# A change to a kernel

A Trainium2 kernel in raw Bass. Each change is traced through the code before it is run; then its result is given, and at the end why.

## The inputs

From the reference program:

~~~python
kernel_name = 'mk_adaln_ffn_d2_seqx_r8_5d6784'
~~~

The reference program's inputs, by name, type and shape:

~~~text
x: float32 [128, 32, 512]
cond_128: float32 [128, 128]
fside_S_0: float32 [32]
L0_cond_W0: float32 [128, 128]
L0_cond_b0: float32 [128]
L0_cond_W1: float32 [128, 128]
L0_cond_b1: float32 [128]
L0_cond_W2: float32 [128, 8]
L0_cond_b2: float32 [8]
L0_cond_weight: float32 [8, 32, 32, 1]
L0_cond_bias_k: float32 [8, 32]
L0_ffn_W_up: float32 [512, 512]
L0_ffn_gate_w: float32 [4, 512]
L0_ffn_expert_bias: float32 [4]
L0_ffn_lora_A: float32 [4, 8, 512]
L0_ffn_lora_B: float32 [4, 512, 8]
L1_cond_weight: float32 [32, 8, 9]
L1_cond_c_weight: float32 [32, 128]
L1_ffn_W_base: float32 [512, 512]
L1_ffn_b_base: float32 [512]
L1_ffn_W_gate: float32 [8, 512]
L1_ffn_A: float32 [8, 16, 512]
L1_ffn_B: float32 [8, 512, 16]
~~~

## The kernel

This version passes the check below. Parts that the changes do not touch are left out, as marked.

~~~python
from contextlib import ExitStack
import concourse.bass as bass
from concourse import mybir
ALU = mybir.AluOpType
ACT = mybir.ActivationFunctionType
AX_X = mybir.AxisListType.X
F32 = mybir.dt.float32
F32R = mybir.dt.float32r
U32 = mybir.dt.uint32
P = 128
B = 128
C = 32
H = 512
SPT = P // C
NT = B // SPT
NQ = 4
NM = H // NQ
KC = H // P
E0, R0 = 4, 8
Z0 = E0 * R0
E1, R1 = 8, 16
KATT = 8
TAPS = 9
GROUPS = 4
GC = C // GROUPS
NP = 8
NB = H // NP
PADB = NB + 1
GP = 2
CG = C // GP
WIN = 2 * NP
PADT = TAPS + 2 * (NP - 1)
HALF = H // 2
L0W = H + Z0 + E0
L1W = HALF + P + E1
XQ = 16 * SPT
EARLY = 4 * P
SOON = 5
REST = 3
LOWEST = -3.4028234663852886e38
def adaln_ffn(nc, x, cond, fside, W0, b0, W1, b1, W2, b2, wmix, bias_k, w_up, gate_w,
# ... lines 42 to 44 left out
    rows_dram = nc.dram_tensor("agg_rows", [B * C], F32, kind="Internal").ap()
    mix_dram = nc.dram_tensor("agg_mix", [B, C * C], F32, kind="Internal").ap()
    with ExitStack() as ctx:
        def sb(name, shape, dt=F32):
            return ctx.enter_context(nc.sbuf_tensor(name, shape, dt))
        def sem(name):
            return ctx.enter_context(nc.semaphore(name))
        def bank(name, banks=1):
            return ctx.enter_context(nc.psum_tensor(name, [P, banks, 512], F32))
        ps_mix, ps_conv, ps_turn, ps_ct = (bank(n) for n in ("ps_mix", "ps_conv", "ps_turn", "ps_ct"))
        ps_up, ps_base = bank("ps_up", 2), bank("ps_base", 2)
        cond_s, W0_s, W1_s = sb("cond_s", [P, P]), sb("W0_s", [P, P]), sb("W1_s", [P, P])
        W2_s, b0_s, b1_s = sb("W2_s", [P, KATT]), sb("b0_s", [P, 1]), sb("b1_s", [P, 1])
        b2_s, fside_s = sb("b2_s", [P, KATT]), sb("fside_s", [P, GP])
        biask_s, wctx_s = sb("biask_s", [KATT, C]), sb("wctx_s", [C, P])
        wmix_s, wconv_s = sb("wmix_s", [C, KATT, C]), sb("wconv_s", [C, GC * TAPS])
        ebias_s, bbase_s = sb("ebias_s", [P, E0]), sb("bbase_s", [P, H])
        wup_raw, wbase_raw = sb("wup_raw", [P, NQ, H]), sb("wbase_raw", [P, KC, H])
        ga_raw, a1_raw, g1_raw = sb("ga_raw", [Z0 + E0, H]), sb("a1_raw", [P, H]), sb("g1_raw", [E1, H])
        lb_raw, b1m_raw = sb("lb_raw", [P, E0, NQ, R0]), sb("b1m_raw", [P, E1, NQ, R1])
        ident = sb("ident", [P, P])
        quad = sb("quad", [P, SPT])
        lane4 = sb("lane4", [P, SPT])
        tile_of = sb("tile_of", [P, NT])
        group_of, parity_of = sb("group_of", [C, GROUPS]), sb("parity_of", [C, GP])
        iota8, iota_e = sb("iota8", [P, E1]), sb("iota_e", [P, E0, R0])
        condT, wctxT = sb("condT", [P, P]), sb("wctxT", [P, GP, NP, CG])
        h1T, h2T = sb("h1T", [P, P]), sb("h2T", [P, P])
        lg, mx, negm = sb("lg", [P, KATT]), sb("mx", [P, 1]), sb("negm", [P, 1])
        ex, exsum, exrec = sb("ex", [P, KATT]), sb("exsum", [P, 1]), sb("exrec", [P, 1])
        att, attT = sb("att", [P, KATT]), sb("attT", [KATT, P])
        att_spread = sb("att_spread", [P, NT, KATT])
        agg_b = sb("agg_b", [P, C])
        biasT = sb("biasT", [P, GP, B])
        att_b = sb("att_b", [P, NT, KATT])
        wmix_t = sb("wmix_t", [P, C, KATT])
        rows = sb("rows", [P, B * C])
        up_hi, up_lo = sb("up_hi", [P, KC, L0W], F32R), sb("up_lo", [P, KC, L0W], F32R)
        base_hi = sb("base_hi", [P, NQ, 2, L1W], F32R)
        base_lo = sb("base_lo", [P, NQ, 2, L1W], F32R)
        lb_w, lb_tmp = sb("lb_w", [3 * Z0, H], F32R), sb("lb_tmp", [3 * Z0, H], F32R)
        b1_hi, b1_lo = sb("b1_hi", [P, H], F32R), sb("b1_lo", [P, H], F32R)
        base_p, a1_p, g1_p = sb("base_p", [P, KC, H]), sb("a1_p", [P, H]), sb("g1_p", [E1, H])
        taps = sb("taps", [C, GC, PADT])
        taps_q = sb("taps_q", [C, WIN, GP, GC, NP])
        conv_hi, conv_lo = sb("conv_hi", [P, GP, 2, P], F32R), sb("conv_lo", [P, GP, 2, P], F32R)
        wmix_rep = sb("wmix_rep", [C, KATT, SPT, C])
        lane_rep = sb("lane_rep", [P, SPT, C])
        lb_rep = sb("lb_rep", [P, NQ, 3, E0, R0])
        b1m_t = sb("b1m_t", [P, NQ, E1, R1])
        xt = sb("xt", [P, 2, H])
        prod, gsum = sb("prod", [P, C, KATT]), sb("gsum", [P, C])
        mix_w = sb("mix_w", [P, SPT, C])
        wk_s, mix_b = sb("wk_s", [KATT, C * C]), sb("mix_b", [B, C, C])
        mix_all = sb("mix_all", [P, NT, P])
        xtp = sb("xtp", [P, 2, H])
        beat = sb("beat", [P, 1])
        y32, y_hi, y_lo = sb("y32", [P, KC, P]), sb("y_hi", [P, KC, P], F32R), sb("y_lo", [P, KC, P], F32R)
        gl0, m80, ix0 = sb("gl0", [P, 8]), sb("m80", [P, 8]), sb("ix0", [P, 8], U32)
        zm = sb("zm", [P, 3, Z0])
        zT = sb("zT", [3 * Z0, P], F32R)
        x1s = sb("x1s", [P, NP, PADB])
        x1b = sb("x1b", [P, 2, H])
        xq = sb("xq", [P, GP, SPT, PADB])
        xq_hi, xq_lo = sb("xq_hi", [P, GP, SPT, PADB], F32R), sb("xq_lo", [P, GP, SPT, PADB], F32R)
        c32, c_hi, c_lo = sb("c32", [P, GP, SPT * NB]), sb("c_hi", [P, NQ, P], F32R), sb("c_lo", [P, NQ, P], F32R)
        m81, ix1 = sb("m81", [P, 8]), sb("ix1", [P, 8], U32)
        e2, den, erec = sb("e2", [P, 1]), sb("den", [P, 1]), sb("erec", [P, 1])
        r1, route = sb("r1", [P, E1]), sb("route", [P, E1])
        hw = sb("hw", [P, E1, R1])
        hT_hi, hT_lo = sb("hT_hi", [P, P], F32R), sb("hT_lo", [P, P], F32R)
        ot = sb("ot", [P, 2, H])
        in_cond, in_mlp = sem("in_cond"), [sem(f"in_mlp{n}") for n in range(3)]
        in_mix, in_bias, in_ctx, in_conv = sem("in_mix"), sem("in_bias"), sem("in_ctx"), sem("in_conv")
        in_rows, in_b1 = sem("in_rows"), sem("in_b1")
        in_up, in_base = [sem("in_up0"), sem("in_up1")], [sem("in_base0"), sem("in_base1")]
        in_small0, in_a1, in_fside, in_gate = sem("in_small0"), sem("in_a1"), sem("in_fside"), sem("in_gate")
        x_in = [sem("x_in0"), sem("x_in1")]
        rows_out, rows_in = sem("rows_out"), [sem("rows_in0"), sem("rows_in_rest")]
        xq_in, stored = [sem("xq_in0"), sem("xq_in1")], [sem("stored0"), sem("stored1")]
        ident_zero, ident_ready, consts_ready = sem("ident_zero"), sem("ident_ready"), sem("consts_ready")
        wctx_turned, wctx_copied, table_loaded = sem("wctx_turned"), sem("wctx_copied"), sem("table_loaded")
        masks_ready, taps_zero, taps_ready = sem("masks_ready"), sem("taps_zero"), sem("taps_ready")
        cond_turned, cond_copied = sem("cond_turned"), sem("cond_copied")
        ctx_done = sem("ctx_done")
        mlp_done, gelu_done = sem("mlp_done"), sem("gelu_done")
        att_step, exp_done, att_turned = sem("att_step"), sem("exp_done"), sem("att_turned")
        attT_copied, spread_ready, aggb_done, attb_done = (sem("attT_copied"), sem("spread_ready"),
                                                           sem("aggb_done"), sem("attb_done"))
        aggb_ready, ctx_ready, attb_ready = sem("aggb_ready"), sem("ctx_ready"), sem("attb_ready")
        wmix_turned, wmix_ready, conv_turned, conv_ready = (sem("wmix_turned"), sem("wmix_ready"),
                                                            sem("conv_turned"), sem("conv_ready"))
        convhi_ready = sem("convhi_ready")
        wmix_copied, lane_copied, lb_copied, b1_copied = (sem("wmix_copied"), sem("lane_copied"),
                                                          sem("lb_copied"), sem("b1_copied"))
        fill_done, fill_hi, fill_lo = sem("fill_done"), sem("fill_hi"), sem("fill_lo")
        basep_ready, a1p_ready, g1p_ready = sem("basep_ready"), sem("a1p_ready"), sem("g1p_ready")
        prod_done, gsum_done, mixw_done = sem("prod_done"), sem("gsum_done"), sem("mixw_done")
        mix_done, y32_done, yhi_done, ylo_done = sem("mix_done"), sem("y32_done"), sem("yhi_done"), sem("ylo_done")
        up_done, gate0_step, z_ready, zt_done, zT_ready = (sem("up_done"), sem("gate0_step"), sem("z_ready"),
                                                           sem("zt_done"), sem("zT_ready"))
        upgate_done, basegate_done = sem("upgate_done"), sem("basegate_done")
        in_wk, mixb_done, mixb_ready, mixb_out, mix_in = (sem("in_wk"), sem("mixb_done"), sem("mixb_ready"),
                                                          sem("mixb_out"), sem("mix_in"))
        mix_zero, xtp_done = sem("mix_zero"), sem("xtp_done")
        lb_done, x1_done, x1b_done = sem("lb_done"), sem("x1_done"), sem("x1b_done")
        xqhi_done, xqlo_done, ct_done = sem("xqhi_done"), sem("xqlo_done"), sem("ct_done")
        conv_done, c32_done, chi_done, clo_done = sem("conv_done"), sem("c32_done"), sem("chi_done"), sem("clo_done")
        c32b_done = sem("c32b_done")
        base_done, gate1_step, m81_ready, e2_ready, hw_done = (sem("base_done"), sem("gate1_step"), sem("m81_ready"),
                                                               sem("e2_ready"), sem("hw_done"))
        zhi_done, slots_ready = sem("zhi_done"), sem("slots_ready")
        ht_done, hthi_done, htlo_done = sem("ht_done"), sem("hthi_done"), sem("htlo_done")
        delta_done, out_done = sem("delta_done"), sem("out_done")
        fills = []
        def up_columns(w, q):
            return w[:, :, 0:H].rearrange("p k (j q m) -> p q k j m", j=2, q=NQ)[:, q]
        for q in range(NQ):
            fills.append(((in_up[q * 2 // NQ], 32), [wup_raw[:, q, k * P:(k + 1) * P] for k in range(KC)], KC, NM,
                          up_columns(up_hi, q), up_columns(up_lo, q)))
        ga = [ga_raw[:, k * P:(k + 1) * P] for k in range(KC)]
        fills.append(((in_small0, 64), ga, KC, Z0 + E0, up_hi[:, :, H:L0W], up_lo[:, :, H:L0W]))
        LB_FILL = len(fills)
        fills.append(((lb_copied, 1), [lb_rep[:, q].rearrange("m a e r -> m (a e r)")
                                        for q in range(NQ)], NQ, NM, None, None))
        for k in range(KC):
            cols = slice(k * P, (k + 1) * P)
            fills.append(((basep_ready, KC), [base_p[:, dc, cols] for dc in range(KC)], KC, P,
                          base_hi[:, k, :, 0:HALF].rearrange("m j (k d) -> m j k d", k=2),
                          base_lo[:, k, :, 0:HALF].rearrange("m j (k d) -> m j k d", k=2)))
        fills.append(((a1p_ready, 1), [a1_p[:, k * P:(k + 1) * P] for k in range(KC)], KC, P,
                      base_hi[:, :, 0, HALF:HALF + P], base_lo[:, :, 0, HALF:HALF + P]))
        fills.append(((b1_copied, 1), [b1m_t[:, q].rearrange("m e r -> m (e r)") for q in range(NQ)], NQ, NM,
                      b1_hi[:].rearrange("p (m q) -> p q m", q=NQ), b1_lo[:].rearrange("p (m q) -> p q m", q=NQ)))
        fills.append(((g1p_ready, 1), [g1_p[:, k * P:(k + 1) * P] for k in range(KC)], KC, E1,
                      base_hi[:, :, 0, HALF + P:L1W], base_lo[:, :, 0, HALF + P:L1W]))
        NF = len(fills)
        NF1 = LB_FILL + 1
        NF2 = NF1 + KC
        bank_of = [ps_up[:, 0], ps_up[:, 1], ps_base[:, 0], ps_base[:, 1], ps_ct[:, 0], ps_turn[:, 0],
                   ps_base[:, 0], ps_base[:, 1], ps_ct[:, 0], ps_conv[:, 0],
                   ps_base[:, 0], ps_base[:, 1], ps_ct[:, 0]]
        bank_free = [None, None, None, None, (wmix_ready, 1), None,
                     (fill_lo, 3), (fill_lo, 4), (fill_lo, 5), (ctx_ready, 1),
                     (fill_lo, 7), (fill_lo, 8), (fill_lo, 9)]
        assert len(bank_of) == len(bank_free) == NF
        def fill_bank(n, parts=P):
            _, _, cnt, width, hi, _ = fills[n]
            v = bank_of[n][0:parts, 0:cnt * width].rearrange("p (k d) -> p k d", k=cnt)
            if n == LB_FILL or n < NQ:
                v = v.rearrange("p k (j m) -> p k j m", j=2)
            elif len(hi.shape) == 4:
                v = v.rearrange("p (j k) d -> p j k d", j=2)
            return v
        def lora_columns(w):
            return w.rearrange("p (j q m) -> p q j m", j=2, q=NQ)
        def once(tile):
            return not isinstance(tile, int) or 0 <= tile < NT
        def soon(tile):
            return isinstance(tile, int) and tile < SOON
        def after(eng, sem, count):
            if not isinstance(count, int) or count > 0:
                eng.wait_ge(sem, count)
        FIRST, LAST = 4, NT - 2
        STEPS = NT + 2
        def iterate(eng, body):
            for i in range(FIRST):
                body(i, i % 2)
            with eng.Fori(FIRST // 2, LAST // 2) as pair:
                body(pair * 2, 0)
                body(pair * 2 + 1, 1)
            for i in range(LAST, STEPS):
                body(i, i % 2)
        def pair_count(i, par, off):
            return (i + (off - (par + off) % 2)) * 8 + 16
        def chunk_major(c, gp):
            return c[:].rearrange("m k (b g o) -> m g b k o", b=SPT, g=GP)[:, gp]
        def turned(gp):
            return ps_ct[:, 0, gp * HALF:(gp + 1) * HALF].rearrange("m (b k o) -> m b k o", b=SPT, k=KC)
        def conv_columns(w):
            return w[:].rearrange("k g b (p o) -> k (b p) g o", p=NP)
        def conv_turns():
            return ps_mix[:, 0].rearrange("k (s g o) -> k s g o", s=WIN, g=GP)
        def columns_of(x):
            return x.rearrange("p (m j r) -> p j r m", j=2, r=NQ)
        def shifted(j):
            return x1s[:, NQ:NP, 0:NB] if j == 0 else x1s[:, 0:NQ, 1:PADB]
        ps_of = (ps_conv, ps_mix)
        def mix_columns(half):
            return mix_b[:, :, half * C // 2:(half + 1) * C // 2].rearrange("b i o -> b o i")
        def move_x(eng, gp, b):
            eng.dma_start(xq[:, gp, b], x1s[b * C + gp * CG:b * C + (gp + 1) * CG]).then_inc(xq_in[gp], 16)
        block = ctx.enter_context(nc.Block())
        @block.sync
        def _(sp):
            def load_x(t, par):
                sp.dma_start(xt[:, par], x_rows[bass.ds(t * P, P), :]).then_inc(x_in[par], 16)
            def load_base(half):
                k2 = slice(half * KC // 2, (half + 1) * KC // 2)
                sp.dma_start(wbase_raw[:, k2], w_base.rearrange("(k p) h -> p k h", p=P)[:, k2])\
                    .then_inc(in_base[half], 16)
# ... lines 246 to 276 left out
            def body(i, par):
                if once(i):
                    if not isinstance(i, int) or i + 2 < NT:
                        if isinstance(i, int) and i == 0:
                            sp.wait_ge(xtp_done, 1)
                        sp.wait_ge(ylo_done, i + 1)
                        load_x(i + 2, par)
                    sp.wait_ge(x1_done, 2 * (i + 1))
                    for gp in range(GP):
                        for b in range(SPT // 2 + gp):
                            move_x(sp, gp, b)
                if isinstance(i, int) and i < REST:
                    part = (B * C - EARLY) // REST
                    cols = slice(EARLY + i * part, B * C if i == REST - 1 else EARLY + (i + 1) * part)
                    sp.dma_start(rows[:, cols], rows_dram[cols].partition_broadcast(P)).then_inc(rows_in[1], 16)
                if isinstance(i, int) and i == 1:
                    sp.wait_ge(mixb_ready, 2)
                    sp.dma_start(mix_dram, mix_b[:].rearrange("b i o -> b (i o)")).then_inc(mixb_out, 16)
                if isinstance(i, int) and i in (2, 3):
                    if i == 2:
                        sp.wait_ge(mixb_out, 16)
                        sp.wait_ge(mix_zero, 1)
                    for s in range((i - 2) * SPT // 2, (i - 1) * SPT // 2):
                        rows_s = slice(s * C, (s + 1) * C)
                        sp.dma_start(mix_all[rows_s, :, rows_s],
                                     mix_dram.rearrange("(t s) (i o) -> s i t o", s=SPT, o=C)[s]).then_inc(mix_in, 16)
                if once(i - 2):
                    sp.wait_ge(out_done, (i - 1) * 2)
                    sp.dma_start(out_rows[bass.ds((i - 2) * P, P), :], ot[:, par]).then_inc(stored[par], 16)
            iterate(sp, body)
            for par in range(2):
                sp.wait_ge(stored[par], 16 * (NT // 2))
        @block.gpsimd
        def _(pool):
            pool.memset(ident[:], 0.0).then_inc(ident_zero, 1)
            pool.wait_ge(ident_zero, 1)
            pool.affine_select(out=ident[:], in_=ident[:], compare_op=ALU.not_equal, fill=1.0, base=0,
                               pattern=[[-1, P]], channel_multiplier=1).then_inc(ident_ready, 1)
            pool.dma_start(ga_raw[0:Z0], lora_a.rearrange("e r h -> (e r) h")).then_inc(in_small0, 16)
            pool.dma_start(ga_raw[Z0:Z0 + E0], gate_w).then_inc(in_small0, 16)
            for j in range(2):
                pool.dma_start(lb_raw[j * NB:(j + 1) * NB].rearrange("m e q r -> m e (q r)"),
                               lora_b.rearrange("e (m j q) r -> j m e (q r)", j=2, q=NQ)[j]).then_inc(in_small0, 16)
            pool.dma_start(wconv_s[:], wconv.rearrange("o i k -> o (i k)")).then_inc(in_conv, 16)
            pool.iota(iota8[:], [[1, E1]], base=0, channel_multiplier=0,
                      allow_small_or_imprecise_dtypes=True).then_inc(consts_ready, 1)
            pool.iota(iota_e[:], [[1, E0], [0, R0]], base=0, channel_multiplier=0,
                      allow_small_or_imprecise_dtypes=True).then_inc(consts_ready, 1)
            pool.memset(x1s[:], 0.0).then_inc(consts_ready, 1)
            pool.memset(mix_all[:], 0.0).then_inc(mix_zero, 1)
            def make_prod(t):
                after(pool, gsum_done, t * 2)
                pool.tensor_tensor(prod[:], wmix_t[:], att_b[:, bass.ds(t, 1), :].to_broadcast([P, C, KATT]),
                                   ALU.mult).then_inc(prod_done, 1)
            def order_x(t, par):
                pool.tensor_copy(xtp[:, par].rearrange("p (j r m) -> p j r m", j=2, r=NQ), columns_of(xt[:, par]))\
                    .then_inc(xtp_done, 1)
            pool.wait_ge(in_small0, 64)
            for n in range(3):
                cp = pool.tensor_copy(lb_rep[:, :, n], lb_raw[:].rearrange("m e q r -> m q e r"))
            cp.then_inc(lb_copied, 1)
            pool.wait_ge(attb_ready, 1)
            pool.wait_ge(wmix_ready, 1)
            make_prod(0)
            make_prod(1)
            pool.dma_start(b1m_raw[:].rearrange("m e q r -> m e (q r)"),
                           bb1.rearrange("e (m q) r -> m e (q r)", q=NQ)).then_inc(in_b1, 16)
            def order_rows(to, w, done):
                for half in range(2):
                    cols = slice(half * HALF, (half + 1) * HALF)
                    cp = pool.tensor_copy(to[:, cols].rearrange("d (a k m) -> d a k m", a=2, k=NQ),
                                          w[:, cols].rearrange("d (m k a) -> d a k m", a=2, k=NQ))
                cp.then_inc(done, 1)
            pool.wait_ge(in_base[0], 16)
            for dc in range(KC // 2):
                order_rows(base_p[:, dc], wbase_raw[:, dc], basep_ready)
            pool.wait_ge(y32_done, 1)
            pool.wait_ge(yhi_done, 1)
            pool.tensor_tensor(y_lo[:], y32[:], y_hi[:], ALU.subtract).then_inc(ylo_done, 1)
            pool.wait_ge(in_base[1], 16)
            for dc in range(KC // 2, KC):
                order_rows(base_p[:, dc], wbase_raw[:, dc], basep_ready)
            make_prod(2)
            pool.wait_ge(x_in[0], 16)
            order_x(0, 0)
            pool.wait_ge(in_a1, 16)
# ... lines 363 to 367 left out
            def body(i, par):
                if once(i - 1):
                    for gp in range(GP):
                        pool.wait_ge(xqhi_done, 2 * i - 1 + gp)
                        pool.wait_ge(xq_in[gp], i * XQ)
                        pool.tensor_tensor(xq_lo[:, gp], xq[:, gp], xq_hi[:, gp], ALU.subtract)\
                            .then_inc(xqlo_done, 1)
                    if isinstance(i, int) and i == 1:
                        pool.wait_ge(in_rows, 32)
                    if once(i + 1):
# ... lines 378 to 380 left out
                    for j in range(2):
                        pool.tensor_tensor(columns_of(x1b[:, 1 - par])[:, j], shifted(j), columns_of(bbase_s[:])[:, j],
                                           ALU.add).then_inc(x1b_done, 1)
                if isinstance(i, int) and i + 3 < SOON:
                    make_prod(i + 3)
                if once(i + 1):
                    if not once(i - 1):
                        pool.wait_ge(x_in[1 - par], 16)
                    order_x(i + 1, 1 - par)
                if once(i + 1):
                    pool.wait_ge(y32_done, i + 2)
                    pool.wait_ge(yhi_done, i + 2)
                    pool.tensor_tensor(y_lo[:], y32[:], y_hi[:], ALU.subtract).then_inc(ylo_done, 1)
            iterate(pool, body)
        @block.scalar
        def _(act):
            for half in range(2):
                q2 = slice(half * NQ // 2, (half + 1) * NQ // 2)
                act.dma_start(wup_raw[NB:P, q2], w_up.rearrange("(m j q) h -> j m q h", j=2, q=NQ)[1, :, q2])\
                    .then_inc(in_up[half], 16)
            act.wait_ge(ident_ready, 1)
            act.activation(h1T[:, 0:1], ident[:, 0:1], ACT.Gelu).then_inc(table_loaded, 1)
            act.wait_ge(in_mlp[0], 32)
            act.wait_ge(mlp_done, 1)
            act.wait_ge(table_loaded, 1)
            act.activation(h1T[:], ps_mix[:, 0, 0:P], ACT.Gelu, bias=b0_s[:, 0:1]).then_inc(gelu_done, 1)
            act.wait_ge(in_mlp[1], 32)
            act.wait_ge(mlp_done, 2)
            act.activation(h2T[:], ps_mix[:, 0, 0:P], ACT.Gelu, bias=b1_s[:, 0:1]).then_inc(gelu_done, 1)
            act.activation(ex[:, 0:1], ident[:, 0:1], ACT.Exp).then_inc(table_loaded, 1)
            def high_part(n):
                act.wait_ge(fill_done, n + 1)
                if n == LB_FILL:
                    v = fill_bank(n, 3 * Z0)
                    act.activation(lora_columns(lb_w[0:2 * Z0]), v[0:2 * Z0], ACT.Copy).then_inc(fill_hi, 1)
                    act.activation(lora_columns(lb_tmp[2 * Z0:]), v[2 * Z0:], ACT.Copy).then_inc(fill_hi, 1)
                else:
                    act.activation(fills[n][4], fill_bank(n), ACT.Copy).then_inc(fill_hi, 1)
            def x_high(i, gp):
                act.wait_ge(xq_in[gp], i * XQ)
                after(act, conv_done, 2 * i - 3 + gp)
                act.activation(xq_hi[:, gp], xq[:, gp], ACT.Copy).then_inc(xqhi_done, 1)
            def z_high(t):
                act.wait_ge(zt_done, t + 1)
                act.activation(zT[:], ps_turn[0:3 * Z0, 0, 0:P], ACT.Copy).then_inc(zhi_done, 1)
            def conv_out(t):
                act.wait_ge(conv_done, 2 * t + 1)
                after(act, ct_done, 2 * t - 1)
                for b in range(SPT):
                    cols = slice(b * NB, (b + 1) * NB)
                    act.activation(c32[:, 0, cols], ps_of[0][:, 0, cols], ACT.Identity,
                                   bias=biasT[:, 0, bass.ds(t * SPT + b, 1)]).then_inc(c32_done, 1)
            def y_high(t):
                act.wait_ge(y32_done, t + 1)
                act.activation(y_hi[:], y32[:], ACT.Copy).then_inc(yhi_done, 1)
            act.wait_ge(att_step, 3)
            act.wait_ge(table_loaded, 2)
            act.activation(ex[:], lg[:], ACT.Exp, bias=negm[:, 0:1], accum_out=exsum[:, 0:1]).then_inc(exp_done, 1)
            act.wait_ge(taps_ready, 1)
            act.wait_ge(masks_ready, 6)
            windows = bass.AP(taps, 0, [[GC * PADT, C], [1, WIN], [PADT, GC], [1, NP]])
            for g in range(GP):
                act.activation(taps_q[:, :, g], windows, ACT.Copy, scale=parity_of[:, g:g + 1])\
                    .then_inc(taps_ready, 1)
            for n in range(LB_FILL):
                high_part(n)
            y_high(0)
            high_part(LB_FILL)
            act.wait_ge(conv_turned, 1)
            act.activation(conv_columns(conv_hi), conv_turns(), ACT.Copy).then_inc(convhi_ready, 1)
            def body(i, par):
                if once(i - 1):
                    x_high(i, 0)
                if once(i - 2):
                    act.wait_ge(m81_ready, i - 1)
                    act.activation(e2[:], m81[:, 0:1], ACT.Exp, bias=m81[:, 1:2], scale=-1.0).then_inc(e2_ready, 1)
                if once(i - 1):
                    x_high(i, 1)
                if once(i - 2):
                    act.wait_ge(ht_done, i - 1)
                    act.activation(hT_hi[:], ps_turn[:, 0, 0:P], ACT.Copy).then_inc(hthi_done, 1)
                if isinstance(i, int) and i == 0:
                    high_part(NF1)
                    high_part(NF1 + 1)
                if once(i - 1):
                    conv_out(i - 1)
                if once(i):
                    z_high(i)
                if isinstance(i, int) and i == 0:
                    for n in range(NF1 + 2, NF2):
                        high_part(n)
                    y_high(1)
                if once(i - 1):
                    act.wait_ge(ct_done, i * 2)
                    for gp in range(GP):
                        act.activation(chunk_major(c_hi, gp), turned(gp), ACT.Copy).then_inc(chi_done, 1)
                if once(i):
                    act.wait_ge(x1_done, 2 * (i + 1))
                    for gp in range(GP):
                        for b in range(SPT // 2 + gp, SPT):
                            move_x(act, gp, b)
                if once(i + 1) and once(i - 1):
                    y_high(i + 1)
                if isinstance(i, int) and i == 0:
                    for n in range(NF2, NF):
                        high_part(n)
                    act.wait_ge(mixb_done, 1)
                    act.activation(mix_columns(0), ps_conv[:, 0].rearrange("b (o i) -> b o i", i=C), ACT.Copy)\
                        .then_inc(mixb_ready, 1)
            iterate(act, body)
        @block.vector
        def _(dve):
            dve.wait_ge(ident_ready, 1)
            dve.tensor_reduce(quad[:], ident[:].rearrange("p (j r) -> p j r", j=SPT), AX_X, ALU.add)\
                .then_inc(masks_ready, 1)
            dve.tensor_reduce(lane4[:], ident[:].rearrange("p (t j) -> p j t", j=SPT), AX_X, ALU.add)\
                .then_inc(masks_ready, 1)
            dve.tensor_reduce(tile_of[:], ident[:].rearrange("p (t j) -> p t j", j=SPT), AX_X, ALU.add)\
                .then_inc(masks_ready, 1)
            dve.tensor_reduce(group_of[:], ident[0:C, 0:C].rearrange("p (g r) -> p g r", g=GROUPS), AX_X, ALU.add)\
                .then_inc(masks_ready, 1)
            dve.wait_ge(masks_ready, 4)
            dve.tensor_tensor(parity_of[:], group_of[:, 0:GP], group_of[:, GP:GROUPS], ALU.add).then_inc(masks_ready, 1)
            dve.memset(gl0[:], LOWEST).then_inc(masks_ready, 1)
            dve.memset(taps[:], 0.0).then_inc(taps_zero, 1)
            def low_part(n):
                dve.wait_ge(fill_hi, n + 1 + (n >= LB_FILL))
                if n == LB_FILL:
                    dve.tensor_tensor(lora_columns(lb_w[2 * Z0:]), fill_bank(n, 3 * Z0)[2 * Z0:],
                                      lora_columns(lb_tmp[2 * Z0:]), ALU.subtract).then_inc(fill_lo, 1)
                else:
                    dve.tensor_tensor(fills[n][5], fill_bank(n), fills[n][4], ALU.subtract).then_inc(fill_lo, 1)
            def mix_sums(t, half):
                if half == 0:
                    dve.wait_ge(prod_done, t + 1)
                    after(dve, mixw_done, t * 2)
                o2 = slice(half * C // 2, (half + 1) * C // 2)
                dve.tensor_reduce(gsum[:, o2], prod[:, o2], AX_X, ALU.add).then_inc(gsum_done, 1)
            def mix_blocks(t, half):
                if half == 0:
                    dve.wait_ge(gsum_done, t * 2 + 2)
                    after(dve, mix_done, t)
                b2 = slice(half * SPT // 2, (half + 1) * SPT // 2)
                dve.tensor_tensor(mix_w[:, b2], gsum[:].unsqueeze(1).to_broadcast([P, SPT // 2, C]),
                                  quad[:, b2].unsqueeze(2).to_broadcast([P, SPT // 2, C]), ALU.mult)\
                    .then_inc(mixw_done, 1)
            def y_sum(t):
                if isinstance(t, int) and t == EARLY // P:
                    dve.wait_ge(rows_in[1], 16 * REST)
                dve.wait_ge(mix_done, t + 1)
                after(dve, ylo_done, t)
                dve.tensor_tensor(y32[:], ps_mix[:, 0].rearrange("p (k r) -> p k r", k=KC),
                                  rows[:, bass.ds(t * P, P)].unsqueeze(1).to_broadcast([P, KC, P]),
                                  ALU.add).then_inc(y32_done, 1)
            dve.wait_ge(cond_turned, 1)
            dve.tensor_copy(condT[:], ps_mix[:, 0, 0:P]).then_inc(cond_copied, 1)
            dve.wait_ge(in_mix, 16)
            dve.tensor_copy(wmix_rep[:], wmix_s[:].unsqueeze(2).to_broadcast([C, KATT, SPT, C]))\
                .then_inc(wmix_copied, 1)
            dve.wait_ge(masks_ready, 6)
            dve.tensor_copy(lane_rep[:], lane4[:].unsqueeze(2).to_broadcast([P, SPT, C])).then_inc(lane_copied, 1)
            dve.wait_ge(in_mlp[2], 32)
            dve.wait_ge(mlp_done, 3)
            dve.tensor_tensor(lg[:], ps_mix[:, 0, 0:KATT], b2_s[:], ALU.add).then_inc(att_step, 1)
            dve.wait_ge(att_step, 1)
# ... lines 546 to 595 left out
            def turned_low(t):
                dve.wait_ge(hthi_done, t + 1)
                dve.tensor_tensor(hT_lo[:], ps_turn[:, 0, 0:P], hT_hi[:], ALU.subtract).then_inc(htlo_done, 1)
            def x1_sum(t, par):
                if isinstance(t, int) and t == 0:
                    dve.wait_ge(consts_ready, 3)
                after(dve, xq_in[0], t * XQ)
                after(dve, xq_in[1], t * XQ)
                after(dve, x1b_done, 2 * t)
                dve.wait_ge(xtp_done, t + 1)
                for j in range(2):
                    dve.wait_ge(lb_done, 2 * t + j + 1)
                    dve.tensor_tensor(shifted(j), ps_up[:, j, 0:HALF].rearrange("p (r m) -> p r m", r=NQ),
                                      xtp[:, par, j * HALF:(j + 1) * HALF].rearrange("p (r m) -> p r m", r=NQ),
                                      ALU.add).then_inc(x1_done, 1)
            def z_low(t):
                dve.wait_ge(zhi_done, t + 1)
                dve.tensor_tensor(zT[Z0:2 * Z0], ps_turn[Z0:2 * Z0, 0, 0:P], zT[Z0:2 * Z0], ALU.subtract)\
                    .then_inc(zT_ready, 1)
            def conv_sum(t):
                dve.wait_ge(conv_done, 2 * t + 2)
                after(dve, ct_done, 2 * t)
                dve.tensor_tensor(c32[:, 1].rearrange("p (b m) -> p b m", b=SPT),
                                  ps_of[1][:, 0, 0:HALF].rearrange("p (b m) -> p b m", b=SPT),
                                  biasT[:, 1, bass.ds(t * SPT, SPT)].unsqueeze(2).to_broadcast([P, SPT, NB]),
                                  ALU.add).then_inc(c32b_done, 1)
            def turn_c(t, gp):
                if gp == 0:
                    after(dve, clo_done, 2 * t)
                if gp == 0:
                    dve.wait_ge(c32_done, (t + 1) * SPT)
                else:
                    dve.wait_ge(c32b_done, t + 1)
                dve.transpose(ps_ct[:, 0, gp * HALF:(gp + 1) * HALF], c32[:, gp]).then_inc(ct_done, 1)
            def out_sum(i, par, j):
                if j == 0:
                    dve.wait_ge(delta_done, i - 1)
                    dve.wait_ge(x1b_done, 2 * (i - 1))
                    after(dve, stored[par], pair_count(i, par, -4))
                dve.tensor_tensor(ot[:, par, j * HALF:(j + 1) * HALF], ps_base[:, j, 0:HALF],
                                  x1b[:, par, j * HALF:(j + 1) * HALF], ALU.add).then_inc(out_done, 1)
# ... lines 637 to 639 left out
            def body(i, par):
# ... lines 641 to 674 left out
                if once(i):
                    dve.wait_ge(upgate_done, i + 1)
                    dve.tensor_tensor(gl0[:, 0:E0], ps_up[:, 1, HALF + Z0:HALF + Z0 + E0], ebias_s[:], ALU.add)\
                        .then_inc(gate0_step, 1)
                    dve.wait_ge(gate0_step, i * G0 + 1)
# ... lines 680 to 692 left out
                    dve.scalar_tensor_tensor(zm[:], iota_e[:].rearrange("p e r -> p (e r)").unsqueeze(1)
                                             .to_broadcast([P, 3, Z0]), ix0[:, 0:1],
                                             ps_up[:, 1, HALF:HALF + Z0].unsqueeze(1).to_broadcast([P, 3, Z0]),
                                             ALU.is_equal, ALU.mult).then_inc(z_ready, 1)
                if once(i - 2):
                    turned_low(i - 2)
                if isinstance(i, int) and i == 0:
                    low_part(NF1)
                if once(i - 1):
# ... lines 702 to 705 left out
                if once(i - 1):
                    turn_c(i - 1, 1)
                if isinstance(i, int) and i == 0:
                    low_part(NF1 + 1)
                if once(i):
# ... lines 711 to 720 left out
                if once(i + 1):
                    y_sum(i + 1)
                if isinstance(i, int) and i == 0:
                    for n in range(NF1 + 2, NF):
                        low_part(n)
                    dve.wait_ge(mixb_done, 2)
                    dve.tensor_copy(mix_columns(1), ps_turn[:, 0].rearrange("b (o i) -> b o i", i=C))\
                        .then_inc(mixb_ready, 1)
                    dve.wait_ge(consts_ready, 1)
                    dve.wait_ge(fill_lo, NF)
                    dve.tensor_copy(slots, iota8[:]).then_inc(slots_ready, 1)
            iterate(dve, body)
        @block.tensor
        def _(pe):
            pe.wait_ge(ident_ready, 1)
            def fill(n):
                load, blocks, cnt, width, _, _ = fills[n]
                pe.wait_ge(*load)
                if bank_free[n]:
                    pe.wait_ge(*bank_free[n])
                for k, src in enumerate(blocks):
                    rows_in_, cols = src.shape[0], width
                    outp = 3 * Z0 if n == LB_FILL else P
                    mm = pe.transpose(bank_of[n][0:outp, k * cols:(k + 1) * cols], src,
                                      ident[0:rows_in_, 0:rows_in_])
                mm.then_inc(fill_done, 1)
# ... lines 747 to 779 left out
                                  stop=False, skip_group_check=True)
                if j == 1:
                    pe.wait_ge(ylo_done, t + 1)
                for k in range(KC):
                    mm = pe.matmul(into, y_lo[:, k], up_hi[:, k, cols], start=False,
                                   stop=(k == KC - 1), skip_group_check=True)
                mm.then_inc(done, 1)
            def conv(t, gp, turn=None):
                pe.wait_ge(xqhi_done, 2 * t + gp + 1)
                if gp == 0:
                    after(pe, c32_done, t * SPT)
                else:
                    after(pe, c32b_done, t)
                for n, (rhs, w) in enumerate(((xq_hi, conv_hi), (xq_hi, conv_lo), (xq_lo, conv_hi))):
                    if n == 2:
                        if turn is not None:
                            turn(t - 1)
                        pe.wait_ge(xqlo_done, 2 * t + gp + 1)
                    for part in range(2):
                        mm = pe.matmul(ps_of[gp][:, 0, 0:HALF], w[:, gp, part], rhs[:, gp, :, part:part + NB],
                                       start=(n == 0 and part == 0), stop=(n == 2 and part == 1),
                                       skip_group_check=True)
                mm.then_inc(conv_done, 1)
            def turn_hw(t):
                pe.wait_ge(hw_done, t + 1)
                pe.wait_ge(zT_ready, t + 2 if once(t + 1) else NT)
                pe.transpose(ps_turn[:, 0, 0:P], hw[:].rearrange("p e r -> p (e r)"), ident[:])\
                    .then_inc(ht_done, 1)
            def turn_z(t):
                pe.wait_ge(z_ready, t + 1)
                after(pe, htlo_done, t - 1)
                after(pe, zT_ready, t)
                pe.transpose(ps_turn[0:3 * Z0, 0, 0:P],
                             zm[:].rearrange("p a z -> p (a z)"),
                             ident[:]).then_inc(zt_done, 1)
            def lora_delta(t):
                pe.wait_ge(zT_ready, t + 1)
                for j in range(2):
                    pe.matmul(ps_up[:, j, 0:HALF], zT[:], lb_w[:, j * HALF:(j + 1) * HALF],
                              start=False, stop=True, skip_group_check=True).then_inc(lb_done, 1)
            def mix(t, par):
                pe.wait_ge(x_in[par], pair_of_x(t, par))
                if isinstance(t, int) and t < SOON:
                    pe.wait_ge(mixw_done, (t + 1) * 2)
                    weights = mix_w[:].rearrange("p b o -> p (b o)")
                else:
                    weights = mix_all[:, bass.ds(t, 1), :].rearrange("p t o -> p (t o)")
                if isinstance(t, int) and t == 1:
                    pe.wait_ge(conv_ready, 1)
                if once(t - 2):
                    pe.wait_ge(c32b_done, t - 1)
                for k in range(KC):
                    mm = pe.matmul(ps_mix[:, 0, k * P:(k + 1) * P], xt[:, par, k * P:(k + 1) * P], weights,
                                   start=True, stop=True)
                mm.then_inc(mix_done, 1)
            def pair_of_x(t, par):
                return (t - par) * 8 + 16
            fill(0)
            fill(1)
            pe.wait_ge(in_ctx, 16)
            pe.wait_ge(attb_ready, 1)
            pe.transpose(ps_conv[:, 0, 0:C], wctx_s[:], ident[0:C, 0:C]).then_inc(wctx_turned, 1)
            fill(2)
            pe.wait_ge(aggb_ready, 1)
            mix(0, 0)
            pe.wait_ge(wctx_copied, 1)
            for gp in range(GP):
                mm = pe.matmul(ps_conv[:, 0, gp * B:(gp + 1) * B], wctxT[:, gp].rearrange("c p o -> c (p o)"), condT[:],
                               start=True, stop=True)
            mm.then_inc(ctx_done, 1)
            for n in range(3, NF1):
                fill(n)
            pe.wait_ge(taps_ready, 1 + GP)
# ... lines 853 to 861 left out
            def body(i, par):
                last = isinstance(i, int) and i >= NT
                if once(i):
                    pe.wait_ge(yhi_done, i + 1)
                    after(pe, x1_done, i)
                    up_half(i, 1, slice(HALF, L0W), upgate_done)
                if isinstance(i, int) and i < 2:
                    up_half(i, 0, slice(0, HALF), up_done)
                if isinstance(i, int) and i == 0:
                    for n in range(NF1, NF2 - 1):
                        fill(n)
                    pe.wait_ge(fill_lo, NF1)
                if isinstance(i, int) and i == 1:
                    pe.wait_ge(consts_ready, 3)
                    pe.wait_ge(fill_lo, NF)
                    pe.wait_ge(mixb_ready, 2)
                    pe.wait_ge(slots_ready, 1)
                if once(i - 1):
                    if last and once(i - 2):
# ... lines 881 to 885 left out
                if once(i):
                    if isinstance(i, int) and i < 2:
                        turn_z(i)
                    else:
                        up_half(i, 0, slice(0, HALF), up_done, turn_z)
                    if isinstance(i, int) and i == 0:
                        fill(NF2 - 1)
                    lora_delta(i)
# ... lines 894 to 902 left out
                if once(i + 1):
                    mix(i + 1, 1 - par)
                if isinstance(i, int) and i == 0:
                    for n in range(NF2, NF):
                        fill(n)
                    pe.wait_ge(in_wk, 16)
                    pe.wait_ge(fill_lo, NF2)
                    for half, to in enumerate((ps_conv, ps_turn)):
                        pe.matmul(to[:, 0], attT[:], wk_s[:, half * H:(half + 1) * H], start=True, stop=True)\
                            .then_inc(mixb_done, 1)
                if once(i - 1):
                    for j, width, done in ((0, L1W, basegate_done), (1, HALF, base_done)):
# ... lines 915 to 926 left out
                        mm.then_inc(done, 1)
                if isinstance(i, int) and i == FIRST - 1:
                    pe.wait_ge(mix_in, 16 * SPT)
            iterate(pe, body)
_INS = ['x', 'cond_128', 'fside_S_0', 'L0_cond_W0', 'L0_cond_b0', 'L0_cond_W1', 'L0_cond_b1', 'L0_cond_W2',
# ... lines 932 to 934 left out
def kernel(**inputs):
# ... lines 936 to 941 left out
    for name in _INS:
        a = _np.ascontiguousarray(inputs[name])
        arrays[f"in_{name}"] = a
        args.append(nc.dram_tensor(f"in_{name}", a.shape, _mybir.dt.from_np(a.dtype), kind="ExternalInput").ap())
    out = nc.dram_tensor("out_x", (B, C, H), F32, kind="ExternalOutput")
# ... lines 947 to 949 left out
~~~

## The check

Each version is built for the chip and then run in the instruction-level simulator with its race detector on. The run must end, and the outputs must be finite and agree with the reference within bounds. A version can fail by a data race, a semaphore race, a deadlock, NaN or inf, wrong values, a read of memory that it has not written, or a refusal by the build. The simulator fills memory that was never written with NaN and refuses most reads of bytes that still belong to an earlier tile. The race detector takes semaphore waits and drains, with what follows from them, as order. Queue order serves between TensorE's matmuls and transposes, except in the row-tile case below; on another engine it does not order a compute instruction's write after an earlier compute instruction's read, whatever the distance. It also counts as data races, when nothing orders them, two engines on one PSUM bank and 32-partition quadrant, reads included; two matmuls from different row tiles of one tiling mode into one bank and quadrant; and two Pool instructions in which different Q7 cores both read or both write the same 16 partitions, the cores being counted from each operand's start partition. A wait on an engine's compute instruction covers its earlier compute instructions. Most reads of SBUF or PSUM bytes last written under another tensor's name are refused, padding included.

## Change 1, to the kernel above

~~~diff
--- before.py
+++ after.py
@@ -82,7 +82,7 @@
         up_hi, up_lo = sb("up_hi", [P, KC, L0W], F32R), sb("up_lo", [P, KC, L0W], F32R)
         base_hi = sb("base_hi", [P, NQ, 2, L1W], F32R)
         base_lo = sb("base_lo", [P, NQ, 2, L1W], F32R)
-        lb_w, lb_tmp = sb("lb_w", [3 * Z0, H], F32R), sb("lb_tmp", [3 * Z0, H], F32R)
+        lb_w, lb_tmp = sb("lb_w", [P, H], F32R), sb("lb_tmp", [3 * Z0, H], F32R)
         b1_hi, b1_lo = sb("b1_hi", [P, H], F32R), sb("b1_lo", [P, H], F32R)
         base_p, a1_p, g1_p = sb("base_p", [P, KC, H]), sb("a1_p", [P, H]), sb("g1_p", [E1, H])
         taps = sb("taps", [C, GC, PADT])
@@ -102,7 +102,7 @@
         y32, y_hi, y_lo = sb("y32", [P, KC, P]), sb("y_hi", [P, KC, P], F32R), sb("y_lo", [P, KC, P], F32R)
         gl0, m80, ix0 = sb("gl0", [P, 8]), sb("m80", [P, 8]), sb("ix0", [P, 8], U32)
         zm = sb("zm", [P, 3, Z0])
-        zT = sb("zT", [3 * Z0, P], F32R)
+        zT = sb("zT", [P, P], F32R)
         x1s = sb("x1s", [P, NP, PADB])
         x1b = sb("x1b", [P, 2, H])
         xq = sb("xq", [P, GP, SPT, PADB])
@@ -153,7 +153,7 @@
         c32b_done = sem("c32b_done")
         base_done, gate1_step, m81_ready, e2_ready, hw_done = (sem("base_done"), sem("gate1_step"), sem("m81_ready"),
                                                                sem("e2_ready"), sem("hw_done"))
-        zhi_done, slots_ready = sem("zhi_done"), sem("slots_ready")
+        zhi_done, slots_ready, spare_zero = sem("zhi_done"), sem("slots_ready"), sem("spare_zero")
         ht_done, hthi_done, htlo_done = sem("ht_done"), sem("hthi_done"), sem("htlo_done")
         delta_done, out_done = sem("delta_done"), sem("out_done")
         fills = []
@@ -422,7 +422,7 @@
                 act.activation(xq_hi[:, gp], xq[:, gp], ACT.Copy).then_inc(xqhi_done, 1)
             def z_high(t):
                 act.wait_ge(zt_done, t + 1)
-                act.activation(zT[:], ps_turn[0:3 * Z0, 0, 0:P], ACT.Copy).then_inc(zhi_done, 1)
+                act.activation(zT[0:3 * Z0], ps_turn[0:3 * Z0, 0, 0:P], ACT.Copy).then_inc(zhi_done, 1)
             def conv_out(t):
                 act.wait_ge(conv_done, 2 * t + 1)
                 after(act, ct_done, 2 * t - 1)
@@ -503,10 +503,12 @@
             dve.tensor_tensor(parity_of[:], group_of[:, 0:GP], group_of[:, GP:GROUPS], ALU.add).then_inc(masks_ready, 1)
             dve.memset(gl0[:], LOWEST).then_inc(masks_ready, 1)
             dve.memset(taps[:], 0.0).then_inc(taps_zero, 1)
+            dve.memset(zT[3 * Z0:].bitcast(F32), 0.0).then_inc(spare_zero, 1)
+            dve.memset(lb_w[3 * Z0:].bitcast(F32), 0.0).then_inc(spare_zero, 1)
             def low_part(n):
                 dve.wait_ge(fill_hi, n + 1 + (n >= LB_FILL))
                 if n == LB_FILL:
-                    dve.tensor_tensor(lora_columns(lb_w[2 * Z0:]), fill_bank(n, 3 * Z0)[2 * Z0:],
+                    dve.tensor_tensor(lora_columns(lb_w[2 * Z0:3 * Z0]), fill_bank(n, 3 * Z0)[2 * Z0:],
                                       lora_columns(lb_tmp[2 * Z0:]), ALU.subtract).then_inc(fill_lo, 1)
                 else:
                     dve.tensor_tensor(fills[n][5], fill_bank(n), fills[n][4], ALU.subtract).then_inc(fill_lo, 1)
@@ -813,6 +815,8 @@
                              zm[:].rearrange("p a z -> p (a z)"),
                              ident[:]).then_inc(zt_done, 1)
             def lora_delta(t):
+                if isinstance(t, int) and t == 0:
+                    pe.wait_ge(spare_zero, 2)
                 pe.wait_ge(zT_ready, t + 1)
                 for j in range(2):
                     pe.matmul(ps_up[:, j, 0:HALF], zT[:], lb_w[:, j * HALF:(j + 1) * HALF],
~~~

### Trace

1. The hunks, in order.
- `lb_w` grows from `[3 * Z0, H]` = [96, 512] to [128, 512], F32R. `lb_tmp` stays [96, 512].
- `zT` grows from [96, 128] to [128, 128], F32R.
- A new semaphore `spare_zero` is added.
- `z_high` writes `zT[0:3 * Z0]` in place of `zT[:]`.
- On the vector queue, two memsets write `zT[3 * Z0:]` and `lb_w[3 * Z0:]` (partitions 96 to 127) through `bitcast(F32)`, each incrementing `spare_zero` by 1.
- `low_part` for `LB_FILL` writes `lb_w[2 * Z0:3 * Z0]` in place of `lb_w[2 * Z0:]`.
- `lora_delta(0)` on the tensor queue first waits for `spare_zero` >= 2. Its matmuls keep their text but now contract over 128 rows.

2. Space and semaphores. The free size per partition is unchanged: `lb_w` takes 512 × 4 = 2048 bytes and `zT` 128 × 4 = 512 bytes. A tensor with fewer than 128 partitions already reserves its bytes on all of them, so the total does not grow. Counting the printed `sem(...)` calls gives about 109 before the change, so one more stays far below the 256 that the Trainium skill's overview page states.

3. Shapes in `z_high`. The output `zT[0:96]` is [96, 128], and the input `ps_turn[0:3 * Z0, 0, 0:P]` is [96, 128]. With `zT[:]` left in place the shapes would have been 128 against 96; the hunk handles that. `z_low` writes `zT[Z0:2 * Z0]`, partitions 32 to 63, and is unaffected.

4. Shapes in the LoRA fill. `high_part(LB_FILL)` writes `lb_w[0:2 * Z0]` from `v[0:2 * Z0]`, 64 rows each, and `lb_tmp[2 * Z0:]` from `v[2 * Z0:]`. With `lb_tmp` still 96 rows and `fill_bank(n, 3 * Z0)` 96 rows, both slices have 32. In `low_part`, the output `lb_w[64:96]` has 32 rows, and so do `fill_bank(n, 3 * Z0)[64:]` and `lb_tmp[64:]`. All three start at partition 64. `lora_columns` rearranges only the free dimension, so it takes the slice unchanged.

5. Who writes rows 96 to 127 before the first read? In `zT`, `z_high` covers 0 to 95 and `z_low` 32 to 63. In `lb_w`, the fill covers 0 to 63 and 64 to 95. The spare rows of both therefore depend on the two memsets alone, under the tensors' own names. `zT[3 * Z0:]` gives [32, 128] and `lb_w[3 * Z0:]` gives [32, 512]: the whole spare region, including both column halves that `lora_delta` reads. No NaN fill is left there.

6. Legality of the memsets. They are vector instructions into SBUF, starting at partition 96, a quadrant start, over 32 partitions. Both dtypes are 4 bytes wide, so the view changes neither the count nor the alignment, and 0.0 has the same bits either way. Could the builder object to an F32R matmul operand whose rows were written through an F32 view? The Trainium skill does not say, and no printed line decides it; it remains a small uncertainty.

7. Order between the memsets and the first matmul. At i = 0, `lora_delta(i)` is called with the Python integer 0, because `iterate` runs `range(FIRST)` = 0 to 3 unrolled. The added `pe.wait_ge(spare_zero, 2)` precedes the `for j` loop. Each memset increments on completion, and only two increments exist, so the value 2 means both rows have landed. The semaphore is never cleared and no other instruction touches it, so a wait cannot be met by a different pair of increments.

8. Later trips. At t = 1, a middle trip such as t = 10 inside the `Fori`, and t = 31, no wait on `spare_zero` is issued. Does anything rewrite the spare rows then? `z_high(t)` stops at row 96 and the printed `z_low(t)` at row 64; `lb_w` is filled once. The earlier tensor-engine wait precedes all those matmuls on the same queue, so the memsets stay ordered before them. Inside the `Fori`, i is not an int and the `isinstance` test is false, so the loop body gains no instruction.

9. Write-after-read on `zT`. The transpose `turn_z(t)` waits `zT_ready` >= t, then `zt_done` lets `z_high(t)` overwrite rows 0 to 95 which `lora_delta(t - 1)` read. That ordering must come from waits in the chain. For t >= 1, `upgate_done` = t + 1 comes from `up_half(t, 1, ...)`, issued on the tensor queue after `after(pe, x1_done, i)`; `x1_sum(t - 1)` in turn waits `lb_done`, with `x1_done` reaching 2t. `x1_done` >= i alone counts only up to t for trip t, so it is not the whole proof. A closer chain is `zt_done` itself: `turn_z(t)` stands behind `lora_delta(t - 1)` on the tensor queue, and the TensorE page says matmuls start and complete in program order. The `zt_done` increment therefore covers the older matmuls. Enlarging the contraction by 32 rows adds reads only to rows never written again.

10. Deadlock. The memsets stand after `taps_zero` and before any later vector wait. Their queue has passed only `ident_ready` and `masks_ready` >= 4, the latter satisfied by four reductions above. Nothing there depends on `lora_delta`, so the new tensor wait always ends. `masks_ready` and `taps_zero` keep their counts.

11. Vector neighbours of the memsets. The preceding `taps` memset and the following instructions touch other tensors or, in `low_part`, rows 64 to 95. Scalar writes go to rows 0 to 95, disjoint from 96 to 127. There is no earlier read or write of the spare bytes to be ordered against.

12. The matmul. `zT[:]` is [128, 128] stationary and the `lb_w` half is [128, 256] moving, both starting at partition 0, with the output one 256-column piece of one `ps_up` bank. The output partitions stay 0 to 127, so bank, quadrants and accumulation with `start=False` are as before. A row span of 96 rows already exceeded a 64-row tile, so no new mix of row tiles arises. The product adds 32 terms 0 × 0 to each sum, finite and exact, leaving hi·hi + lo·hi + hi·lo intact.

13. Parts of `body`, `up_half` and the kernel are left out; no printed line suggests another use of the spare rows there.

14. Weighing. No fault follows from the printed lines. The riskiest new access is the matmul's read of `zT` and `lb_w` rows 96 to 127, and `pe.wait_ge(spare_zero, 2)` at t = 0, with the two memsets covering every byte, closes it. The builder's view of the bitcast remains the one open doubt. The forecast is a pass.

Verdict before the run: it passes the check (chance of passing: 90 in 100).

### Result

The version passed the check. It also gave the right result on a Trainium2 chip.

## Why change 1 passed

A near version failed with a data race:

~~~text
RaceCondition: Serialization hazard (Pool instruction with Q7 core 6 writing SBUF partitions 96-111 then Pool instruction with Q7 core 0 writing SBUF partitions 96-111): the earlier instruction is Pool instruction #15 and engine Pool is only synchronized with Pool instructions through #5 when the current instruction issues; two Q7 cores both reading, or both writing, the same 16 SBUF partitions at the same time can corrupt data and hang the Pool engine (seen on trn2 hardware). Make the Pool engine wait for the earlier instruction's completion before it issues the current one.
Earlier instruction:
[cut]
~~~

From that version to this one:

~~~diff
--- before.py
+++ after.py
@@ -324,6 +324,4 @@
                       allow_small_or_imprecise_dtypes=True).then_inc(consts_ready, 1)
             pool.memset(x1s[:], 0.0).then_inc(consts_ready, 1)
-            pool.memset(zT[3 * Z0:].bitcast(F32), 0.0).then_inc(spare_zero, 1)
-            pool.memset(lb_w[3 * Z0:].bitcast(F32), 0.0).then_inc(spare_zero, 1)
             pool.memset(mix_all[:], 0.0).then_inc(mix_zero, 1)
             def make_prod(t):
@@ -506,4 +504,6 @@
             dve.memset(gl0[:], LOWEST).then_inc(masks_ready, 1)
             dve.memset(taps[:], 0.0).then_inc(taps_zero, 1)
+            dve.memset(zT[3 * Z0:].bitcast(F32), 0.0).then_inc(spare_zero, 1)
+            dve.memset(lb_w[3 * Z0:].bitcast(F32), 0.0).then_inc(spare_zero, 1)
             def low_part(n):
                 dve.wait_ge(fill_hi, n + 1 + (n >= LB_FILL))
~~~

The new rows 96 to 127 of `zT` and `lb_w` must be zero before `lora_delta(0)` reads them. `dve.memset(zT[3 * Z0:].bitcast(F32), 0.0)` and its `lb_w` twin write them, each adding 1 to `spare_zero`, and `pe.wait_ge(spare_zero, 2)` orders the first matmul behind both. No other printed line writes those rows.

The engine that issues the memsets was the weak place. The near version issued them on Pool, between the start-0 memsets of `x1s` and `mix_all`, with no wait between. Pool counts Q7 cores from the operand's start partition, so core 6 writes partitions 96-111 of a start-0 operand, while core 0 writes them for an operand starting at 96. The message names core 6 and then core 0, with Pool synchronized only through #5 while the earlier instruction is #15. The pair is likely `x1s`, then `zT`. The `lb_w` to `mix_all` step would be core 0 and then core 6; no run shows it reported.

The rule comes from the message; the GPSIMD page adds that consecutive Pool instructions are no barrier between cores. Moving the two lines to the vector queue leaves `x1s` and `mix_all` adjacent, both starting at 0, with the same core on each group.

The trace in hindsight. The forecast was right. Steps 5 and 7 decided it: the memsets cover every spare byte and the wait reaches 2. Step 11 is false in "or, in `low_part`, rows 64 to 95": `z_low` also writes `zT` rows 32 to 63, as step 3 had it; those rows are still disjoint from 96 to 127. Step 2's "about 109" recounts to 110 printed semaphores before the change. Step 6's doubt about the F32 view is settled: the build accepted it. Steps 9, 11 and 13 rest partly on left-out lines. The trace did not ask why the memsets stand on the vector engine, which is what the near version shows to matter.

To carry over. When a change adds a memset of a partition slice such as 96 to 127, check the issuing engine: on Pool, an unwaited neighbour whose operand starts at another partition can put two Q7 cores on the same 16 partitions. Then check that the reader waits for every such memset.
